# Attention-stage bias preparation: splitting the value bias on GpSimd, with the first group's vector work reordered

A Trainium2 kernel in raw Bass, reviewed for correctness before it was run.

## The reference

~~~python
import numpy as np
import jax
import jax.numpy as jnp
def _softmax(x, axis=-1):
    return jax.nn.softmax(x, axis=axis)
def _gelu(x):
    return jax.nn.gelu(x, approximate=True)
def _silu(x):
    return jax.nn.silu(x)
def _sigmoid(x):
    return jax.nn.sigmoid(x)
def _layernorm(x, axis=-1, eps=1e-05):
    m = jnp.mean(x, axis=axis, keepdims=True)
    v = jnp.var(x, axis=axis, keepdims=True)
    return (x - m) / jnp.sqrt(v + eps)
def _scatter_add(tgt, idx, src, axis=0):
    return tgt.at[idx].add(src)
def _segment_sum(src, seg, n):
    return jax.ops.segment_sum(src, seg, n)
kernel_name = 'mk_hybrid_d1_jaxref_r4_37da21'
def setup_inputs(seed: int=0):
    np.random.seed(seed)
    _w = jnp.asarray
    def _L0_attn_a_setup():
        import jax, jax.numpy as jnp
        import numpy as np
        HEADS = 8
        DIM_HEAD = 64
        SCALE = DIM_HEAD ** (-0.5)
        key = jax.random.key(seed)
        k1, k2, k3, k4 = jax.random.split(key, 4)
        B, N, C = (4, 4096, 256)
        x = jax.random.normal(k1, (B, N, C), dtype=jnp.float32)
        Wqkv = jax.random.normal(k2, (C, DIM_HEAD * 3), dtype=jnp.float32) * C ** (-0.5)
        Wout = jax.random.normal(k3, (DIM_HEAD, C), dtype=jnp.float32) * DIM_HEAD ** (-0.5)
        bout = jax.random.normal(k4, (C,), dtype=jnp.float32) * 0.01
        return {'x': x, 'Wqkv': Wqkv, 'Wout': Wout, 'bout': bout}
    _L0_attn_a_in = _L0_attn_a_setup()
    def _L0_attn_b_setup():
        import jax, jax.numpy as jnp
        import numpy as np
        B, T, C = (4, 512, 256)
        key = jax.random.key(seed)
        ks = jax.random.split(key, 9)
        s = 1.0 / np.sqrt(C)
        return {'x': jax.random.normal(ks[0], (B, T, C), dtype=jnp.float32), 'Wq': jax.random.uniform(ks[1], (C, C), jnp.float32, -s, s), 'bq': jax.random.uniform(ks[2], (C,), jnp.float32, -s, s), 'Wk': jax.random.uniform(ks[3], (C, C), jnp.float32, -s, s), 'bk': jax.random.uniform(ks[4], (C,), jnp.float32, -s, s), 'Wv': jax.random.uniform(ks[5], (C, C), jnp.float32, -s, s), 'bv': jax.random.uniform(ks[6], (C,), jnp.float32, -s, s), 'Wo': jax.random.uniform(ks[7], (C, C), jnp.float32, -s, s), 'bo': jax.random.uniform(ks[8], (C,), jnp.float32, -s, s)}
    _L0_attn_b_in = _L0_attn_b_setup()
    def _L0_ffn_setup():
        import jax, jax.numpy as jnp
        import numpy as np
        from jax.scipy.linalg import expm
        B, S, D, E, K, NROT = (2, 512, 256, 8, 2, 3)
        EPS = 1e-05
        def _gelu(x):
            return jax.nn.gelu(x, approximate=False)
        def _forward(x, ln_gamma, ln_beta, abel_w, abel_b, moe_gate_w, moe_gate_b, ew1, eb1, ew2, eb2, gens, gc_w, gc_b):
            residual = x
            mu = jnp.mean(x, axis=-1, keepdims=True)
            var = jnp.mean((x - mu) ** 2, axis=-1, keepdims=True)
            xn = (x - mu) * jax.lax.rsqrt(var + EPS) * ln_gamma + ln_beta
            abel_out = _gelu(xn @ abel_w + abel_b)
            logits = xn @ moe_gate_w + moe_gate_b
            topw, topi = jax.lax.top_k(logits, K)
            topw = jax.nn.softmax(topw, axis=-1)
            w_dense = jnp.sum(jax.nn.one_hot(topi, E, dtype=xn.dtype) * topw[..., None], axis=-2)
            h = _gelu(jnp.einsum('bsd,edh->ebsh', xn, ew1) + eb1[:, None, None, :])
            eo = jnp.einsum('ebsh,ehd->ebsd', h, ew2) + eb2[:, None, None, :]
            moe_out = jnp.einsum('ebsd,bse->bsd', eo, w_dense)
            for i in range(NROT):
                moe_out = moe_out @ expm(gens[i])
            combined = jnp.concatenate([abel_out, moe_out], axis=-1)
            gate = jax.nn.sigmoid(combined @ gc_w + gc_b)
            mixed = abel_out * (1.0 - gate) + moe_out * gate
            return residual + mixed
        key = jax.random.key(seed)
        ks = jax.random.split(key, 16)
        sc = 0.02
        x = jax.random.normal(ks[0], (B, S, D), jnp.float32)
        ln_gamma = 1.0 + sc * jax.random.normal(ks[1], (D,), jnp.float32)
        ln_beta = sc * jax.random.normal(ks[2], (D,), jnp.float32)
        abel_w = sc * jax.random.normal(ks[3], (D, D), jnp.float32)
        abel_b = sc * jax.random.normal(ks[4], (D,), jnp.float32)
        moe_gate_w = sc * jax.random.normal(ks[5], (D, E), jnp.float32)
        moe_gate_b = sc * jax.random.normal(ks[6], (E,), jnp.float32)
        ew1 = sc * jax.random.normal(ks[7], (E, D, 2 * D), jnp.float32)
        eb1 = sc * jax.random.normal(ks[8], (E, 2 * D), jnp.float32)
        ew2 = sc * jax.random.normal(ks[9], (E, 2 * D, D), jnp.float32)
        eb2 = sc * jax.random.normal(ks[10], (E, D), jnp.float32)
        g = sc * jax.random.normal(ks[11], (NROT, D, D), jnp.float32)
        gens = 0.5 * (g - jnp.swapaxes(g, -1, -2))
        gc_w = sc * jax.random.normal(ks[12], (2 * D, 1), jnp.float32)
        gc_b = sc * jax.random.normal(ks[13], (1,), jnp.float32)
        return dict(x=x, ln_gamma=ln_gamma, ln_beta=ln_beta, abel_w=abel_w, abel_b=abel_b, moe_gate_w=moe_gate_w, moe_gate_b=moe_gate_b, ew1=ew1, eb1=eb1, ew2=ew2, eb2=eb2, gens=gens, gc_w=gc_w, gc_b=gc_b)
    _L0_ffn_in = _L0_ffn_setup()
    _d = {'L0_attn_a_x': _L0_attn_a_in['x'], 'L0_attn_a_Wqkv': _L0_attn_a_in['Wqkv'], 'L0_attn_a_Wout': _L0_attn_a_in['Wout'], 'L0_attn_a_bout': _L0_attn_a_in['bout'], 'L0_attn_b_Wq': _L0_attn_b_in['Wq'], 'L0_attn_b_bq': _L0_attn_b_in['bq'], 'L0_attn_b_Wk': _L0_attn_b_in['Wk'], 'L0_attn_b_bk': _L0_attn_b_in['bk'], 'L0_attn_b_Wv': _L0_attn_b_in['Wv'], 'L0_attn_b_bv': _L0_attn_b_in['bv'], 'L0_attn_b_Wo': _L0_attn_b_in['Wo'], 'L0_attn_b_bo': _L0_attn_b_in['bo'], 'L0_ffn_ln_gamma': _L0_ffn_in['ln_gamma'], 'L0_ffn_ln_beta': _L0_ffn_in['ln_beta'], 'L0_ffn_abel_w': _L0_ffn_in['abel_w'], 'L0_ffn_abel_b': _L0_ffn_in['abel_b'], 'L0_ffn_moe_gate_w': _L0_ffn_in['moe_gate_w'], 'L0_ffn_moe_gate_b': _L0_ffn_in['moe_gate_b'], 'L0_ffn_ew1': _L0_ffn_in['ew1'], 'L0_ffn_eb1': _L0_ffn_in['eb1'], 'L0_ffn_ew2': _L0_ffn_in['ew2'], 'L0_ffn_eb2': _L0_ffn_in['eb2'], 'L0_ffn_gens': _L0_ffn_in['gens'], 'L0_ffn_gc_w': _L0_ffn_in['gc_w'], 'L0_ffn_gc_b': _L0_ffn_in['gc_b']}
    _x0 = _d['L0_attn_a_x']
    _d['L0_attn_a_x'] = jax.random.normal(jax.random.fold_in(jax.random.key(seed), 1), (2, 2048, 256), dtype=_x0.dtype)
    del _x0
    return _d
def reference(L0_attn_a_x, L0_attn_a_Wqkv, L0_attn_a_Wout, L0_attn_a_bout, L0_attn_b_Wq, L0_attn_b_bq, L0_attn_b_Wk, L0_attn_b_bk, L0_attn_b_Wv, L0_attn_b_bv, L0_attn_b_Wo, L0_attn_b_bo, L0_ffn_ln_gamma, L0_ffn_ln_beta, L0_ffn_abel_w, L0_ffn_abel_b, L0_ffn_moe_gate_w, L0_ffn_moe_gate_b, L0_ffn_ew1, L0_ffn_eb1, L0_ffn_ew2, L0_ffn_eb2, L0_ffn_gens, L0_ffn_gc_w, L0_ffn_gc_b):
    def _L0_attn_a_ref(x, Wqkv, Wout, bout):
        import jax, jax.numpy as jnp
        import numpy as np
        HEADS = 8
        DIM_HEAD = 64
        SCALE = DIM_HEAD ** (-0.5)
        B, N, C = x.shape
        h = HEADS
        d = DIM_HEAD // h
        qkv = x @ Wqkv
        q, k, v = jnp.split(qkv, 3, axis=-1)
        to_heads = lambda t: t.reshape(B, N, h, d).transpose(0, 2, 1, 3)
        q = to_heads(q) * SCALE
        k = jax.nn.softmax(to_heads(k), axis=-1)
        v = to_heads(v)
        context = jnp.einsum('bhnd,bhne->bhde', k, v)
        out = jnp.einsum('bhnd,bhde->bhne', q, context)
        out = out.transpose(0, 2, 1, 3).reshape(B, N, h * d)
        return out @ Wout + bout
    def _L0_attn_b_ref(x, Wq, bq, Wk, bk, Wv, bv, Wo, bo):
        import jax, jax.numpy as jnp
        import numpy as np
        B, T, C = (4, 512, 256)
        Bs, Ts, Cs = x.shape
        Q = x @ Wq.T + bq
        K = x @ Wk.T + bk
        V = x @ Wv.T + bv
        scale = 1.0 / jnp.sqrt(jnp.asarray(Cs, x.dtype))
        scores = jnp.einsum('btc,bsc->bts', Q, K) * scale
        causal = jnp.tril(jnp.ones((Ts, Ts), dtype=bool))[None]
        scores = jnp.where(causal, scores, jnp.asarray(-jnp.inf, x.dtype))
        w = jax.nn.softmax(scores, axis=-1)
        out = jnp.einsum('bts,bsc->btc', w, V)
        return out @ Wo.T + bo
    def _L0_ffn_ref(x, ln_gamma, ln_beta, abel_w, abel_b, moe_gate_w, moe_gate_b, ew1, eb1, ew2, eb2, gens, gc_w, gc_b):
        import jax, jax.numpy as jnp
        import numpy as np
        from jax.scipy.linalg import expm
        B, S, D, E, K, NROT = (2, 512, 256, 8, 2, 3)
        EPS = 1e-05
        def _gelu(x):
            return jax.nn.gelu(x, approximate=False)
        def _forward(x, ln_gamma, ln_beta, abel_w, abel_b, moe_gate_w, moe_gate_b, ew1, eb1, ew2, eb2, gens, gc_w, gc_b):
            residual = x
            mu = jnp.mean(x, axis=-1, keepdims=True)
            var = jnp.mean((x - mu) ** 2, axis=-1, keepdims=True)
            xn = (x - mu) * jax.lax.rsqrt(var + EPS) * ln_gamma + ln_beta
            abel_out = _gelu(xn @ abel_w + abel_b)
            logits = xn @ moe_gate_w + moe_gate_b
            topw, topi = jax.lax.top_k(logits, K)
            topw = jax.nn.softmax(topw, axis=-1)
            w_dense = jnp.sum(jax.nn.one_hot(topi, E, dtype=xn.dtype) * topw[..., None], axis=-2)
            h = _gelu(jnp.einsum('bsd,edh->ebsh', xn, ew1) + eb1[:, None, None, :])
            eo = jnp.einsum('ebsh,ehd->ebsd', h, ew2) + eb2[:, None, None, :]
            moe_out = jnp.einsum('ebsd,bse->bsd', eo, w_dense)
            for i in range(NROT):
                moe_out = moe_out @ expm(gens[i])
            combined = jnp.concatenate([abel_out, moe_out], axis=-1)
            gate = jax.nn.sigmoid(combined @ gc_w + gc_b)
            mixed = abel_out * (1.0 - gate) + moe_out * gate
            return residual + mixed
        return _forward(x, ln_gamma, ln_beta, abel_w, abel_b, moe_gate_w, moe_gate_b, ew1, eb1, ew2, eb2, gens, gc_w, gc_b)
    x = L0_attn_a_x
    x = x + _L0_attn_a_ref(_layernorm(x, axis=-1), L0_attn_a_Wqkv, L0_attn_a_Wout, L0_attn_a_bout)
    x = x + _L0_ffn_ref(_layernorm(x, axis=-1), L0_ffn_ln_gamma, L0_ffn_ln_beta, L0_ffn_abel_w, L0_ffn_abel_b, L0_ffn_moe_gate_w, L0_ffn_moe_gate_b, L0_ffn_ew1, L0_ffn_eb1, L0_ffn_ew2, L0_ffn_eb2, L0_ffn_gens, L0_ffn_gc_w, L0_ffn_gc_b)
    x = x + _L0_attn_b_ref(_layernorm(x, axis=-1), L0_attn_b_Wq, L0_attn_b_bq, L0_attn_b_Wk, L0_attn_b_bk, L0_attn_b_Wv, L0_attn_b_bv, L0_attn_b_Wo, L0_attn_b_bo)
    x = x + _L0_ffn_ref(_layernorm(x, axis=-1), L0_ffn_ln_gamma, L0_ffn_ln_beta, L0_ffn_abel_w, L0_ffn_abel_b, L0_ffn_moe_gate_w, L0_ffn_moe_gate_b, L0_ffn_ew1, L0_ffn_eb1, L0_ffn_ew2, L0_ffn_eb2, L0_ffn_gens, L0_ffn_gc_w, L0_ffn_gc_b)
    return x
_drawn_inputs = setup_inputs
def setup_inputs(seed=0):
    import zlib
    import numpy as np
    out = dict(_drawn_inputs(seed))
    spreads = {}
    factors = {'L0_attn_a_bout': 8.0,
     'L0_attn_b_Wq': 8.0,
     'L0_attn_b_bq': 8.0,
     'L0_attn_b_Wk': 8.0,
     'L0_attn_b_bk': 8.0,
     'L0_attn_b_Wv': 8.0,
     'L0_attn_b_bv': 8.0,
     'L0_attn_b_Wo': 8.0,
     'L0_attn_b_bo': 8.0,
     'L0_ffn_ln_gamma': 8.0,
     'L0_ffn_ln_beta': 8.0,
     'L0_ffn_abel_b': 8.0,
     'L0_ffn_moe_gate_w': 7.475,
     'L0_ffn_moe_gate_b': 8.0,
     'L0_ffn_ew1': 7.045,
     'L0_ffn_eb1': 8.0,
     'L0_ffn_ew2': 6.838,
     'L0_ffn_eb2': 8.0,
     'L0_ffn_gens': 8.0,
     'L0_ffn_gc_w': 8.0}
    for name, (base, spread) in spreads.items():
        noise = np.random.default_rng([zlib.crc32(name.encode()), seed]).standard_normal(out[name].shape)
        drawn = base * np.exp(spread * noise) if base else spread * noise
        out[name] = jnp.asarray(drawn.astype(out[name].dtype))
    for name, factor in factors.items():
        out[name] = (out[name] * factor).astype(out[name].dtype)
    return out
~~~

## The kernel before

This version passed the check below.

Parts that the change does not touch are left out, as marked.

~~~python
from collections import namedtuple
from contextlib import ExitStack
import concourse.bass as bass
from concourse import mybir
F32, F32R, BF16, I32 = mybir.dt.float32, mybir.dt.float32r, mybir.dt.bfloat16, mybir.dt.int32
ACT, ALU, AX = mybir.ActivationFunctionType, mybir.AluOpType, mybir.AxisListType
P = 128
EPS = 1e-5
BANK = 512
LOWEST = -3.0e38
Early = namedtuple("Early", "first_rows rows_of choose locate turn raise_ residual route logits rank turn_rows")
Projections = namedtuple("Projections", "sync vector scalar tensor biases")
Stage = namedtuple("Stage", "sync gpsimd vector scalar tensor norm statistics early scattered")
def build(nc, d, out):
    B, N, C = d["L0_attn_a_x"].shape
    HD = d["L0_attn_a_Wout"].shape[0]
    E, _, H = d["L0_ffn_ew1"].shape
    NROT = d["L0_ffn_gens"].shape[0]
    HEADS = 8
    DH = HD // HEADS
    T = B * N
    NT = T // P
    BT = N // P
    KC = C // P
    HC = H // P
    GT = BANK // P
    NG = NT // GT
    SLOTS = 2 * T // P + E - 1
    REGION = T + P
    CW = C + 2
    WORK = 7168
    ROUTE = 669
    SMALL = 5632
    QROW = 32
    DUMPS = 4
    TABLES_AT, LATE_AT = 512, T - 2560
    ctx = ExitStack()
    with ctx:
        def sb(name, shape, dt=F32):
            return ctx.enter_context(nc.sbuf_tensor(name, shape, dt))
        taken = []
        def sem(name):
            taken.append(nc.alloc_semaphore(name))
# ... lines 44 to 48 left out
        def under(name, shape, dt):
            with nc.sbuf_tensor(name, shape, dt) as t:
                return t
        LOWS = 4
# ... lines 53 to 65 left out
        gcb = sb("gcb", [P, 1])
        eb1p = sb("eb1p", [2 * QROW + E, H], BF16)
        eb2p = sb("eb2p", [2 * QROW + E, C], BF16)
        abbp = sb("abbp", [2 * QROW + 1, C + E], BF16)
        vbp = sb("vbp", [2 * QROW + 1, C], BF16)
        sel = sb("sel", [2 * QROW + E, E, P], BF16)
        wa_low = under("wa_low", [P, KC * C], F32)
        wa = sb("wa", [P, KC, C])
# ... lines 74 to 96 left out
        bank = ctx.enter_context(nc.psum_tensor("bank", [P, 8, BANK], F32))
        xg = nc.dram_tensor("slots_in", (E * REGION + P, CW), F32).ap()
        yg = nc.dram_tensor("results", (2 * T + 2 * P * DUMPS, CW), F32).ap()
        low1 = nc.dram_tensor("low1", (E, P, KC * H), F32).ap()
        low2 = nc.dram_tensor("low2", (E, P, HC * C), F32).ap()
        high2 = nc.dram_tensor("high2", (E, P, HC * C), F32).ap()
        xs_out = nc.dram_tensor("residual", (NG, P, GT * C), F32).ap()
        ab_out = nc.dram_tensor("dense", (NG, P, GT * C), F32).ap()
        turning = nc.dram_tensor("rotation", (P, KC * C), F32).ap()
        class Arena:
            def __init__(self, flat):
                self.flat, self.at = flat, 0
            def take(self, *shape, dt=F32, rows=P):
# ... lines 110 to 114 left out
                self.at += w
                assert self.at <= self.flat.shape[1], self.at
                if dt != F32:
                    v = v.bitcast(dt)
# ... lines 119 to 128 left out
        R = flat(xh)[:, 0:KC * C].rearrange("p (c j) -> p c j", c=KC)
        def cols(view, bc):
            return view.unsqueeze(len(view.shape)).to_broadcast(list(view.shape) + [bc])
        HH = HC // 2
        FOLDS = E
# ... lines 134 to 156 left out
        def weights():
# ... lines 158 to 161 left out
            AT = a.take(NROT, KC, C)
            X = a.take(NROT, KC, C)
# ... lines 164 to 177 left out
            STEPS = 24
# ... lines 179 to 204 left out
            POLY = 4
# ... lines 206 to 213 left out
            SMALL_LOADS = 11
            with nc.Block() as block:
# ... lines 216 to 252 left out
                def _(pool):
                    n = 0
                    def then(ins):
                        nonlocal n
                        n += 1
                        ins.then_inc(order, 1)
                        pool.wait_ge(order, n)
                    def select(t, pattern, base, cm, op, fill):
# ... lines 261 to 299 left out
                def _(v):
                    n = 0
                    def then(ins):
                        nonlocal n
                        n += 1
                        ins.then_inc(dve, 1)
                        v.wait_ge(dve, n)
                    def parts(o, src, width, rows):
# ... lines 308 to 410 left out
                def _(act):
# ... lines 412 to 429 left out
                    for q in range(2):
                        act.wait_ge(rot_T, q + 1)
                        copy(act, AT[:, 0], bank[:, 0, :].rearrange("p (c j) -> p c j", c=KC)).then_inc(rot_TS, 1)
                @block.tensor
                def _(pe):
                    def transposed(b, src, m):
# ... lines 436 to 479 left out
                    pe.wait_ge(s_ok, 1)
                    done = NROT * (POLY - 1)
                    s = pe.value_load(sqi[0:1, 0:1], min_val=1, max_val=24)
                    with pe.Fori(0, s) as i:
                        for m in range(NROT):
                            pe.wait_ge(X_ok, i * NROT + (done + m + 1))
                            transposed(m, X[:, m], m).then_inc(sq_T, 1)
                        for m in range(NROT):
                            pe.wait_ge(ET_ok, i * NROT + (m + 1))
                            product(NROT + m, AT[:, m], X[:, m]).then_inc(sq_Y, 1)
                    pe.wait_ge(X_ok, s * NROT + (done + NROT))
                    transposed(0, X[:, 0], 0).then_inc(rot_T, 1)
                    pe.wait_ge(w_ew, 16 * (KC + HC))
# ... lines 493 to 511 left out
                    for c in range(KC):
                        pe.matmul(bank[:, 7, 0:C + E], driftb[:, c, :], abw[:, c, :], start=(c == 0), stop=False)
                    pe.matmul(bank[:, 7, 0:C + E], onesb[0:2 * QROW + 1, :], abbp[:], start=False, stop=True).then_inc(abw_ps, 1)
        def after(eng, semaphore, value):
            if not isinstance(value, int) or value >= 1:
                eng.wait_ge(semaphore, value)
        def projections():
            a = Arena(work[:, LATE_AT:T])
            wq, wk, wv, wo = (a.take(KC, C) for _ in range(4))
            b = Arena(work[:, TABLES_AT:LATE_AT])
            bqc, bvc = b.take(KC), b.take(KC)
            bo, row, rem = b.take(C, rows=1), b.take(C, rows=1), b.take(C, rows=1)
            part = b.take(C, rows=1, dt=BF16)
            woT = wvo
            w_proj, at_ps, at_ok, vb_ok = sem("w_proj"), sem("at_ps"), sem("at_ok"), sem("vb_ok")
            LOADS = 7
            def sync(sp):
                colv = lambda k: d[k].rearrange("(c p) -> p c", p=P)
                for o, k in zip((wq, wk, wv, wo), "qkvo"):
                    sp.dma_start(o, d[f"L0_attn_b_W{k}"].rearrange("(c p) n -> p c n", p=P)).then_inc(w_proj, 16)
                sp.dma_start(bqc, colv("L0_attn_b_bq"), allow_slow_non_contiguous=True).then_inc(w_proj, 16)
                sp.dma_start(bvc, colv("L0_attn_b_bv"), allow_slow_non_contiguous=True).then_inc(w_proj, 16)
                sp.dma_start(bo, d["L0_attn_b_bo"].rearrange("(o n) -> o n", o=1)).then_inc(w_proj, 16)
            def vector(v):
                def then(ins):
                    order.count_one(ins)
                    order.settle(v)
                v.wait_ge(at_ps, 4)
                v.tensor_scalar(qbias[:], bank[:, 5, 0:KC], C ** -0.5, None, ALU.mult).then_inc(vb_ok, 1)
                then(v.tensor_tensor(row, bo, bank[0:1, 4, 0:C], ALU.add))
                then(v.tensor_copy(vbp[0:1, :], row))
                then(v.tensor_tensor(rem, row, vbp[0:1, :], ALU.subtract))
                then(v.tensor_copy(part, rem))
                then(v.tensor_copy(vbp[QROW:QROW + 1, :], part))
                then(v.tensor_tensor(rem, rem, part, ALU.subtract))
                v.tensor_copy(vbp[2 * QROW:2 * QROW + 1, :], rem).then_inc(vb_ok, 1)
                v.wait_ge(vb_ok, 2)
            def scalar(act, between):
                square = lambda b: bank[:, b, :].rearrange("p (c j) -> p c j", c=KC)
                act.wait_ge(at_ps, 1)
                copy(act, woT[:], square(1)).then_inc(at_ok, 1)
                between()
                act.wait_ge(at_ps, 2)
                copy(act, wa[:], square(0), C ** -0.5).then_inc(at_ok, 1)
                act.wait_ge(at_ps, 4)
                copy(act, wvo[:], square(2)).then_inc(at_ok, 1)
                act.wait_ge(at_ok, 3)
            def tensor(pe):
                def product(b, leftT, right):
                    for rc in range(KC):
                        for kc in range(KC):
                            last = pe.matmul(bank[:, b, rc * C:(rc + 1) * C], leftT[:, kc, rc * P:(rc + 1) * P],
# ... lines 564 to 566 left out
                for kc in range(KC):
                    for ic in range(KC):
                        last = pe.transpose(bank[:, 1, kc * C + ic * P:kc * C + (ic + 1) * P],
                                            wo[:, ic, kc * P:(kc + 1) * P], ident[:])
                last.then_inc(at_ps, 1)
                product(0, wq, wk).then_inc(at_ps, 1)
                for j in range(KC):
                    for c in range(KC):
                        pe.matmul(bank[:, 5, j:j + 1], wk[:, c, j * P:(j + 1) * P], bqc[:, c:c + 1],
                                  start=(j == 0 and c == 0), stop=(c == KC - 1), skip_group_check=True)
                pe.wait_ge(at_ok, 1)
                product(2, wv, woT).then_inc(at_ps, 1)
                for c in range(KC):
                    last = pe.matmul(bank[0:1, 4, 0:C], bvc[:, c:c + 1], woT[:, c, :], start=(c == 0), stop=(c == KC - 1))
                last.then_inc(at_ps, 1)
            return Projections(sync, vector, scalar, tensor, vb_ok)
        class Norm:
            def __init__(self, name, arena, ring=2):
                self.ring = ring
                self.st = [arena.take(GT, 6) for _ in range(2)]
                self.sum = [arena.take(GT) for _ in range(ring)]
                self.dif, self.m2, self.var = arena.take(GT), arena.take(GT), arena.take(GT)
                self.args, self.roots_ = arena.take(ring * 2 * GT), arena.take(ring * 2 * GT)
                self.arg, self.root = ([v[:, u * 2 * GT:(u + 1) * 2 * GT].rearrange("p (a t) -> p a t", a=2) for u in range(ring)]
                                       for v in (self.args, self.roots_))
                self.stats_ok, self.sums_ok = sem(name + "_stats"), sem(name + "_sums")
                self.var_ok, self.arg_ok, self.root_ok = sem(name + "_var"), sem(name + "_arg"), sem(name + "_root")
            def statistics(self, v, n, tiles):
                u = n % self.ring
                st, dif, m2, var = self.st[n % 2], self.dif, self.m2, self.var
                for t in range(GT):
                    v.bn_stats(st[:, t, :], tiles[:, t, :]).then_inc(self.stats_ok, 1)
                v.wait_ge(self.stats_ok, GT * (n + 1))
                v.tensor_tensor(self.sum[u], st[:, :, 1], st[:, :, 4], ALU.add).then_inc(self.sums_ok, 1)
                v.tensor_tensor(dif, st[:, :, 1], st[:, :, 4], ALU.subtract).then_inc(self.sums_ok, 1)
                v.tensor_tensor(m2, st[:, :, 2], st[:, :, 5], ALU.add).then_inc(self.sums_ok, 1)
                v.wait_ge(self.sums_ok, 3 * (n + 1))
# ... lines 604 to 614 left out
        class Order:
            def __init__(self, name):
                self.semaphore, self.count = sem(name), 0
            def count_one(self, ins):
                self.count += 1
                ins.then_inc(self.semaphore, 1)
            def settle(self, eng):
                eng.wait_ge(self.semaphore, self.count)
# ... lines 623 to 674 left out
        def context():
# ... lines 676 to 685 left out
            GB = NG // B
            assert B == 2
            fa = Arena(flat(xh)[:, KC * C:])
            ew2T = [fa.take(KC, HH * P) for _ in range(2)]
# ... lines 690 to 697 left out
            FY = (3, 7)
            assert FOLDS == NG
            mix = lambda b: bank[0:HD, 6, C:2 * C] if b == 0 else bank[0:HD, FY[0], 0:C]
            with nc.Block() as block:
                @block.sync
                def _(sp):
                    sp.dma_start(turning, R.rearrange("p c j -> p (c j)")).then_inc(st_high, 16)
# ... lines 705 to 715 left out
                    for k in range(4):
                        sp.wait_ge(st2[k], 16 * FOLDS // 4)
                @block.gpsimd
                def _(pool):
                    nrm.roots(pool, 1)
# ... lines 721 to 727 left out
                def _(v):
# ... lines 729 to 731 left out
                    def rest_first(e):
                        v.wait_ge(high1_ok, KC * (e + 1))
                        after(v, st1[e % 2], 16 * (e // 2))
                        for c in range(KC):
                            v.tensor_tensor(rest1[e % 2][:, c], ew1[:, c, e, :], high1[e % 2][:, c], ALU.subtract).then_inc(rest1_ok, 1)
                    def rest_second(n):
                        e, hs = half(n)
                        v.wait_ge(fold_ok, n + 1)
                        after(v, st2[n % 4], 16 * (n // 4))
                        v.tensor_tensor(rest2[n % 4], bank[:, FY[n % 2], :].rearrange("p (h c) -> p h c", h=HH), ew2[:, hs, e, :],
                                        ALU.subtract).then_inc(rest2_ok, 1)
                    def statistics(g):
                        nrm.statistics(v, g, xs[:, g * GT:(g + 1) * GT, :])
# ... lines 745 to 879 left out
        def mixture(r):
# ... lines 881 to 894 left out
            KEPT = NG + 1 if r == 1 else 2
# ... lines 896 to 899 left out
            RING = 4
            EARLY_GROUPS = 3 if r == 1 else 0
# ... lines 902 to 906 left out
            BYP = GT - 1
# ... lines 908 to 937 left out
            LATE_FOLDS = 2 * E - FOLDS if r == 0 else 0
            ALONG = 3
# ... lines 940 to 960 left out
            LANES = 2 if r == 1 else 1
            scat = [s(f"scattered{k}") for k in range(LANES)]
            GROUP_IN = 16 * 2 * GT
            SCATTERED = GROUP_IN * NG // LANES
            TAILS, TEXP, TROW, DONE, READY = range(1, 6)
            LANDED = READY + r
            SURE = EARLY_GROUPS + 2
# ... lines 968 to 980 left out
            WEIGHTS = 48 if r == 1 else 32
            spilled = [s(f"spilled{k}") for k in range(4)]
            BACK = 32
            RETURNED = ((xs, xs_out), (ab, ab_out)) if r == 1 else ((xs, xs_out),)
# ... lines 985 to 989 left out
            FIRST = 2 * RING - 1
            ROUNDS = 2
            PASS = ROUNDS * RING
            TURNS = (SLOTS - 1 - FIRST) // PASS
            HALF = GT // 2
            assert GT == 4
            TAIL = FIRST + TURNS * PASS
# ... lines 997 to 999 left out
            ORDER = [3, 4, 5, 6, 7, 0, 1, 2] if r == 1 else list(range(NG))
            step_of = {g: p for p, g in enumerate(ORDER)}
            ROUTED = 1 + max(p for p, g in enumerate(ORDER) if g >= EARLY_GROUPS)
            GATED = [0, 1, 5, 6, 7, 2, 3, 4] if r == 1 else list(range(NG))
# ... lines 1004 to 1022 left out
            def statistics(v, g):
                if r == 0:
                    attended(v, g)
                else:
                    nrm.statistics(v, g, xs[:, tiles(g), :])
            def normalise(v, g):
                u, q = g % 2, g % nrm.ring
                v.wait_ge(nrm.root_ok, g + 1)
# ... lines 1031 to 1036 left out
                for t in range(GT):
                    v.tensor_scalar(place[g][:, t, 0:C], xs[:, g * GT + t, :], nrm.root[q][:, 1, t:t + 1],
                                    nb[u][:, 1, t:t + 1], ALU.mult, ALU.add).then_inc(xh_ok, 1)
            def then(v, ins):
                order.count_one(ins)
                order.settle(v)
# ... lines 1043 to 1049 left out
            def choose(v, g):
# ... lines 1051 to 1059 left out
                v.tensor_tensor(cnt[g % 2], oh1, oh2, ALU.add).then_inc(cnt_ok, 1)
                v.tensor_tensor(dtop[:, tiles(g)], m2, m1, ALU.subtract).then_inc(d_ok, 1)
                v.wait_ge(cnt_ok, g + 1)
                csum = found[:, 0]
# ... lines 1064 to 1083 left out
            def vector(v):
# ... lines 1085 to 1090 left out
                def rest_late(n):
# ... lines 1092 to 1094 left out
                    v.tensor_tensor(late_rest[n % 2], bank[:, fold_bank(n), :].rearrange("p (h c) -> p h c", h=HH), ew2[:, hs, e, :],
                                    ALU.subtract).then_inc(rest_ok, 1)
                LATE = {NG - 4: (0,), NG - 3: (1,), NG - 2: (2, 3)} if r == 0 else {NG - 3: (0,), NG - 2: (1,)}
                IN_LOOP = (2, 3, 4) if r == 1 else ()
# ... lines 1099 to 1145 left out
                then(v, v.tensor_scalar(row, row, float(E * REGION), None, ALU.add))
                v.tensor_copy(trow, row).then_inc(tables_ok, 1)
                v.tensor_scalar(done, tincl, float(out_past), None, ALU.add).then_inc(tables_ok, 1)
                def groups_needed():
                    mine_is = texpf[:, 0:RING].unsqueeze(2).to_broadcast([P, RING, E])
# ... lines 1151 to 1194 left out
                def copy_x(j, k, turn):
                    v.wait_ge(xhigh_ok, past + j + 1)
                    since(v, up_ps, j - 1)
                    q = xrT[k % 2]
                    v.scalar_tensor_tensor(f32r(q[:, 1]), bank[:, k % 2, 0:C], 1.0, q[:, 0], ALU.add, ALU.subtract).then_inc(xrT_ok, 1)
                def route_back(j, k, turn):
                    b = k % RING
# ... lines 1202 to 1220 left out
                def step(j, k, turn):
# ... lines 1222 to 1225 left out
                    q = hidT[k % 2]
                    v.tensor_tensor(f32r(q[:, 1]), bank[:, 4 + k % 2, :], q[:, 0], ALU.subtract).then_inc(hidT_ok, 1)
                    if not isinstance(j, int) or j >= 1:
                        results_part(j - 1, (k - 1) % RING, turn if k >= 1 else turn - 1)
# ... lines 1230 to 1248 left out
                def last_tile(g, k):
                    if 0 <= g < NG:
# ... lines 1251 to 1255 left out
                        src = (ab[:, g * GT + t, :], result_row(g, t, 0), result_row(g, t, 1))[k]
                        v.scalar_tensor_tensor(o, src, part, o, ALU.mult, ALU.add).then_inc(last_ok, 1)
                for g in range(NG + 2) if r == 1 else ():
                    u = g % 2
# ... lines 1260 to 1281 left out
                    else:
                        for k in range(3):
                            last_tile(g - 1, k)
                        for h in range(2):
                            whole(g - 2, h)
            def gpsimd(pool):
                for g in range(1, 3) if r == 0 else range(4):
                    nrm.roots(pool, g)
# ... lines 1290 to 1320 left out
            def sync(sp):
# ... lines 1322 to 1330 left out
                def fetch_weights(e):
# ... lines 1332 to 1335 left out
                    else:
                        sp.wait_ge(dn_ps, sp.value_load(done[0:1, e - LOWS:e - LOWS + 1], min_val=out_past, max_val=out_past + SLOTS))
                    sp.dma_start(low1_in[:, e % LOWS].rearrange("p c h -> p (c h)"), low1[e]).then_inc(low_ld, 16)
                    sp.dma_start(low2_in[:, e % LOWS].rearrange("p h c -> p (h c)"), low2[e]).then_inc(low_ld, 16)
# ... lines 1340 to 1342 left out
                EARLY = 2 if r == 0 else 1
# ... lines 1344 to 1421 left out
                for g in range(LOWS - 1):
                    sp.wait_ge(dn_ps, sp.value_load(done[0:1, g + LOWS:g + LOWS + 1], min_val=out_past, max_val=out_past + SLOTS))
                    returned(g)
                if r == 0:
# ... lines 1426 to 1560 left out
            def rank(pe, g):
# ... lines 1562 to 1574 left out
                last.then_inc(rank_ps, 1)
            def tensor(pe):
                def turn_late(n):
                    after(pe, fold_TS, n)
# ... lines 1579 to 1733 left out
            scattered = [(y_st[k], 16 * len(range(k, SLOTS, RING))) for k in range(RING)]
            return Stage(sync, gpsimd, vector, scalar, tensor, nrm, statistics, early, scattered)
        def attention(from_it, after_it):
            x = Arena(flat(xh))
# ... lines 1738 to 1756 left out
            nrm = Norm("b", w)
            assert w.at <= SMALL
            y_ld = [entry_in] + [sem(f"b_results_loaded{k}") for k in range(1, 3)]
            z_ok, ez_ok, gate_ok, x2_ok = sem("b_z"), sem("b_ez"), sem("b_gate"), sem("b_x2")
# ... lines 1761 to 1767 left out
            GB = NG // B
            NR = NT
            EARLY, EARLY_FROM = 3, NR - 4
            chunks = [(n, c) for n in range(NR) for c in range(n % BT // GT + 1)]
            at = {x: k for k, x in enumerate(chunks)}
            tiles = lambda g: slice(g * GT, (g + 1) * GT)
            assert KC * C == BANK and KC == 2
            weights_in = (wa, wvo)
            wlow = (wa_low, wvo_low)
            WA, WVO = range(2)
            QUERIES, WHIGH = 2 * N // (2 * KC * BANK), 4
            def weight(which, part, c, some):
                some = slice(c * C + some.start, c * C + some.stop)
                return wlow[which][:, some] if part else whigh[:, WHIGH + which, some]
            def weighed(n):
                return at[n - 1, (n - 1) % BT // GT] + 1 if n >= 1 else 0
            def blocks(n, c):
                return min(GT, n % BT + 1 - c * GT)
            SWITCH = GB
# ... lines 1787 to 1793 left out
                g, q = n // GT + 1, n % GT
                return (g, q) if g % GB else (None, None)
            def switching(n):
                return n // BT if n % BT == 0 and n >= 1 and n < NR else 0
            def sync(sp):
                y = yg[0:2 * T, :].rearrange("(t p k) c -> p t (k c)", p=P, k=2)
                for g in range(1, NG):
                    k = place(g)
                    if g >= 3:
                        sp.wait_ge(x2_ok, 3 * GT * (2 if g == 3 else g))
                    sp.dma_start(y_at[k].rearrange("p t k c -> p t (k c)"), y[:, tiles(g), :]).then_inc(y_ld[k], 16)
                    sp.dma_start(ab_at[k].rearrange("p t c -> p (t c)"), ab_out[g]).then_inc(y_ld[k], 16)
                for k, many in enumerate((1, NG - 2, 1)):
                    sp.wait_ge(y_ld[k], 32 * many)
            def gpsimd(pool):
                for g in range(NG):
                    nrm.roots(pool, g)
            def vector(v):
                small = order.count_one
                def settled():
                    order.settle(v)
                def gate_in(g):
                    y = y_at[place(g)]
                    v.wait_ge(y_ld[place(g)], 32 * loads(g))
                    small(v.tensor_tensor(zz, y[:, :, :, C], wts[:, tiles(g), :], ALU.mult))
                    settled()
                    small(v.tensor_reduce(z, zz, AX.X, ALU.add))
                    settled()
                    small(v.scalar_tensor_tensor(z, z, gcb[:], zab[:, tiles(g)], ALU.add, ALU.add))
                    settled()
                    v.tensor_scalar(z, z, -87.0, None, ALU.max).then_inc(z_ok, 1)
# ... lines 1825 to 1833 left out
                def gather(g, half):
                    y, a = y_at[place(g)], ab_at[place(g)]
                    some = range(half * GT // 2, (half + 1) * GT // 2)
                    done = 3 * (GT * g + half * GT // 2)
                    for k in range(3):
                        for m, t in enumerate(some):
                            if k >= 1:
                                v.wait_ge(x2_ok, done + (k - 1) * len(some) + m + 1)
                            o = xs[:, g * GT + t, :]
                            src, part = ((a[:, t, :], shut[:, t:t + 1]), (y[:, t, 0, 0:C], gw2[:, t, 0:1]),
                                         (y[:, t, 1, 0:C], gw2[:, t, 1:2]))[k]
                            v.scalar_tensor_tensor(o, src, part, o, ALU.mult, ALU.add).then_inc(x2_ok, 1)
                def statistics(g):
                    v.wait_ge(x2_ok, 3 * GT * (g + 1))
                    nrm.statistics(v, g, xs[:, tiles(g), :])
                def normalise(g):
                    u = g % 2
                    v.wait_ge(nrm.root_ok, g + 1)
# ... lines 1852 to 1857 left out
                def low_keys(g, c):
                    l = g % GB
                    v.wait_ge(khigh_ok, KC * g + c + 1)
                    v.tensor_tensor(f32r(keys[:, l, 1, c]), bank[:, key_bank(g, c), :], keys[:, l, 0, c], ALU.subtract).then_inc(klow_ok, 1)
                def low_queries(g, j):
                    v.wait_ge(qhigh_ok, KC * g + j + 1)
                    v.scalar_tensor_tensor(f32r(queries[:, QUERIES, 1, j]), bank[:, query_bank(g, j), :], qbias[:, j:j + 1], queries[:, QUERIES, 0, j],
                                           ALU.add, ALU.subtract).then_inc(q_ok, 1)
                def low_values(g, h):
                    l, ts = g % GB, slice(h * GT // 2, (h + 1) * GT // 2)
                    v.wait_ge(vhigh_ok, 2 * g + h + 1)
                    v.tensor_tensor(f32r(values[:, l, 1, ts, :].rearrange("p t c -> p (t c)")), bank[:, value_bank(g, h), :],
                                    values[:, l, 0, ts, :].rearrange("p t c -> p (t c)"), ALU.subtract).then_inc(v_ok, 1)
                def low_shares(n, some):
                    for c in range(n % BT // GT + 1)[some]:
# ... lines 1873 to 1875 left out
                        v.tensor_tensor(f32r(shares[:, k % 2, 1, 0:wd]), bank[:, 4 + k % 2, 0:wd], shares[:, k % 2, 0, 0:wd],
                                        ALU.subtract).then_inc(pT_ok, 1)
                def highest(n):
                    i = n % BT
                    v.wait_ge(sc_ps, n + 1)
                    after(v, exp_ok, n - BT + 1)
                    v.tensor_reduce(nmax[:, i:i + 1], psum(0, 4)[:, 0:(i + 1) * P], AX.X, ALU.max, negate=True).then_inc(max_ok, 1)
                def finish(n):
                    i = n % BT
                    v.wait_ge(exp_ok, n + 1)
                    v.reciprocal(rinv[:, i:i + 1], rsum[:, i:i + 1]).then_inc(inv_ok, 1)
                    v.wait_ge(inv_ok, n + 1)
                    v.wait_ge(pv_ok, weighed(n + 1))
                    v.scalar_tensor_tensor(xs[:, n, :], bank[:, 6, n % 2 * C:(n % 2 + 1) * C], rinv[:, i:i + 1], xs[:, n, :],
                                           ALU.mult, ALU.add).then_inc(x3_ok, 1)
                gate_in(0)
                gate_out(0)
                gather(0, 0)
                gather(0, 1)
                statistics(0)
                prepared.vector(v)
                for q in (WA, WVO):
                    v.wait_ge(whigh_ok, q + 1)
                    v.tensor_tensor(f32r(wlow[q][:]), flat(weights_in[q]), whigh[:, WHIGH + q], ALU.subtract).then_inc(wlow_ok, 1)
                gate_in(1)
                normalise(0)
                for c in range(KC):
                    low_keys(0, c)
                gate_out(1)
                gather(1, 0)
                for j in range(KC):
                    low_queries(0, j)
                gather(1, 1)
                for h in range(2):
                    low_values(0, h)
                statistics(1)
                for n in range(NR + 1):
                    g, q = ahead(n)
                    if n >= 1:
                        low_shares(n - 1, slice(0, 2))
                    if EARLY_FROM < n <= EARLY_FROM + EARLY:
# ... lines 1917 to 1956 left out
                    if n < NR and n % GT == 0 and now + 1 < NG:
                        normalise(now + 1)
                    if n < NR and now + 2 < NG:
                        if n % GT == 0:
# ... lines 1961 to 1971 left out
            def scalar(act):
# ... lines 1973 to 1991 left out
                        wd = blocks(n, c) * P
                        copy(act, f32r(shares[:, k % 2, 0, 0:wd]), bank[:, 4 + k % 2, 0:wd]).then_inc(phigh_ok, 1)
                def exponential(n):
                    i = n % BT
                    act.wait_ge(max_ok, n + 1)
                    after(act, pv_ok, weighed(n - 1))
                    after(act, inv_ok, n - BT + 1)
                    act.activation(prob[n % 2][:, 0:(i + 1) * P], psum(0, 4)[:, 0:(i + 1) * P], ACT.Exp,
                                   bias=nmax[:, i:i + 1], accum_out=rsum[:, i:i + 1]).then_inc(exp_ok, 1)
                prepared.scalar(act, lambda: open_gate(0))
                for q in (WA, WVO):
                    copy(act, f32r(whigh[:, WHIGH + q]), flat(weights_in[q])).then_inc(whigh_ok, 1)
                open_gate(1)
                for c in range(KC):
                    high_keys(0, c)
                act.wait_ge(prepared.biases, 1)
                for results_scattered, all_of_them in from_it.scattered:
                    act.wait_ge(results_scattered, all_of_them)
                for j in range(KC):
                    high_queries(0, j)
                for h in range(2):
                    high_values(0, h)
                for n in range(NR + 1):
                    g, q = ahead(n)
                    early = n - EARLY_FROM if EARLY_FROM <= n < EARLY_FROM + EARLY else None
                    if n >= 1:
                        high_shares(n - 1, slice(0, 2))
                    if early is not None:
                        after_it.early.raise_(act, early, 0)
                    if n < NR and n % GT == 1 and n // GT + 2 < NG:
                        open_gate(n // GT + 2)
# ... lines 2023 to 2052 left out
            def tensor(pe):
# ... lines 2054 to 2078 left out
                def value_part(g, h):
# ... lines 2080 to 2083 left out
                    for t in range(h * GT // 2, (h + 1) * GT // 2):
                        o = bank[:, value_bank(g, h), (t % 2) * C:(t % 2 + 1) * C]
                        for c in range(KC):
                            split(o, lambda x: keys[:, g % GB, x, c, t * P:(t + 1) * P],
                                  lambda y: weight(WVO, y, c, slice(0, C)), c == 0, False)
                        last = pe.matmul(o, onesb[0:2 * QROW + 1, :], vbp[:], start=False, stop=True, skip_group_check=True)
                    last.then_inc(v_ps, 1)
                def scores(n):
# ... lines 2092 to 2117 left out
                    for q in range(blocks(n, c)):
                        s = c * GT + q
                        last = split(o, lambda x: shares[:, k % 2, x, q * P:(q + 1) * P], lambda y: values[:, c, y, q, :], s == 0, s == i)
                    last.then_inc(pv_ok, 1)
                def weigh_row(n):
                    turned = n % BT // GT + 1
                    for c in range(turned):
                        weigh(n, c)
                        if c + 2 < turned:
                            turn(n, c + 2)
                prepared.tensor(pe)
                for c in range(KC):
                    key_part(0, c)
                for j in range(KC):
                    query_part(0, j)
                pe.wait_ge(prepared.biases, 2)
                for h in range(2):
                    value_part(0, h)
                for n in range(NR + 1):
                    g, q = ahead(n)
                    early = n - EARLY_FROM if EARLY_FROM <= n < EARLY_FROM + EARLY else None
                    if n >= 1:
                        pe.wait_ge(exp_ok, n)
                        for c in range(min(2, (n - 1) % BT // GT + 1)):
                            turn(n - 1, c)
                        if n == NR:
                            after_it.early.turn_rows(pe, 0)
                    if early is not None:
                        after_it.early.turn(pe, early, 0)
                    if switching(n):
                        for j in range(KC):
# ... lines 2149 to 2177 left out
                    else:
                        weigh_row(n - 1)
            return Stage(sync, gpsimd, vector, scalar, tensor, None, None, None, None)
        weights()
        context()
        release(shared)
        order = Order("v_order")
        loop_sems = {x: sem("loop_" + x) for x in ("spot", "back", "zy", "y", "xrT_ps", "xhigh", "xrT", "up_ps", "hid", "hidT_ps", "hhigh",
                                                   "hidT", "down_ps")}
        prepared = projections()
        first, last = mixture(0), mixture(1)
        middle = attention(first, last)
        with nc.Block() as block:
            @block.sync
            def _(sp):
                first.sync(sp)
                middle.sync(sp)
                last.sync(sp)
            @block.gpsimd
            def _(pool):
                first.gpsimd(pool)
                middle.gpsimd(pool)
                last.gpsimd(pool)
            @block.vector
            def _(v):
                first.vector(v)
                middle.vector(v)
                last.vector(v)
            @block.scalar
            def _(act):
                first.scalar(act)
                middle.scalar(act)
                last.scalar(act)
            @block.tensor
            def _(pe):
                first.tensor(pe)
                middle.tensor(pe)
                last.tensor(pe)
_INS = ["L0_attn_a_x", "L0_attn_a_Wqkv", "L0_attn_a_Wout", "L0_attn_a_bout", "L0_attn_b_Wq", "L0_attn_b_bq",
        "L0_attn_b_Wk", "L0_attn_b_bk", "L0_attn_b_Wv", "L0_attn_b_bv", "L0_attn_b_Wo", "L0_attn_b_bo",
# ... lines 2218 to 2220 left out
def kernel(**inputs):
# ... lines 2222 to 2227 left out
    for name in _INS:
        a = _np.ascontiguousarray(inputs[name])
        arrays[f"in_{name}_dram"] = a
        aps[name] = nc.dram_tensor(f"in_{name}_dram", a.shape, _mybir.dt.from_np(a.dtype), kind="ExternalInput").ap()
    shape = arrays["in_L0_attn_a_x_dram"].shape
    out = nc.dram_tensor("out_0_dram", shape, _mybir.dt.float32, kind="ExternalOutput").ap()
# ... lines 2234 to 2237 left out
~~~

## The change

The Vector queue sits on the critical path as the attention stage starts, and the three-way bf16 split of the folded value bias is a chain of small dependent operations on it. The change leaves only the two PSUM reads, `row` and `qbias`, on Vector and moves the split into `vbp` to GpSimd, chained through `vb_ok`. Consumers now wait for named counts, `QBIAS` and `VBIAS`. Vector also takes the projection biases before `statistics(0)`, and normalises group 0 before gating group 1, so that keys can start sooner.

~~~diff
--- before.py
+++ after.py
@@ -8,9 +8,9 @@
 EPS = 1e-5
 BANK = 512
 LOWEST = -3.0e38
 Early = namedtuple("Early", "first_rows rows_of choose locate turn raise_ residual route logits rank turn_rows")
-Projections = namedtuple("Projections", "sync vector scalar tensor biases")
+Projections = namedtuple("Projections", "sync vector gpsimd scalar tensor biases")
 Stage = namedtuple("Stage", "sync gpsimd vector scalar tensor norm statistics early scattered")
 def build(nc, d, out):
     B, N, C = d["L0_attn_a_x"].shape
     HD = d["L0_attn_a_Wout"].shape[0]
@@ -523,8 +523,9 @@
             bo, row, rem = b.take(C, rows=1), b.take(C, rows=1), b.take(C, rows=1)
             part = b.take(C, rows=1, dt=BF16)
             woT = wvo
             w_proj, at_ps, at_ok, vb_ok = sem("w_proj"), sem("at_ps"), sem("at_ok"), sem("vb_ok")
+            QBIAS, VBIAS = 2, 8
             LOADS = 7
             def sync(sp):
                 colv = lambda k: d[k].rearrange("(c p) -> p c", p=P)
                 for o, k in zip((wq, wk, wv, wo), "qkvo"):
@@ -536,17 +537,25 @@
                 def then(ins):
                     order.count_one(ins)
                     order.settle(v)
                 v.wait_ge(at_ps, 4)
+                v.tensor_tensor(row, bo, bank[0:1, 4, 0:C], ALU.add).then_inc(vb_ok, 1)
                 v.tensor_scalar(qbias[:], bank[:, 5, 0:KC], C ** -0.5, None, ALU.mult).then_inc(vb_ok, 1)
-                then(v.tensor_tensor(row, bo, bank[0:1, 4, 0:C], ALU.add))
-                then(v.tensor_copy(vbp[0:1, :], row))
-                then(v.tensor_tensor(rem, row, vbp[0:1, :], ALU.subtract))
-                then(v.tensor_copy(part, rem))
-                then(v.tensor_copy(vbp[QROW:QROW + 1, :], part))
-                then(v.tensor_tensor(rem, rem, part, ALU.subtract))
-                v.tensor_copy(vbp[2 * QROW:2 * QROW + 1, :], rem).then_inc(vb_ok, 1)
-                v.wait_ge(vb_ok, 2)
+            def gpsimd(pool):
+                done = QBIAS
+                def then(ins):
+                    nonlocal done
+                    done += 1
+                    ins.then_inc(vb_ok, 1)
+                    pool.wait_ge(vb_ok, done)
+                pool.wait_ge(vb_ok, QBIAS)
+                then(pool.tensor_copy(vbp[0:1, :], row))
+                then(pool.tensor_tensor(rem, row, vbp[0:1, :], ALU.subtract))
+                then(pool.tensor_copy(part, rem))
+                then(pool.tensor_copy(vbp[QROW:QROW + 1, :], part))
+                then(pool.tensor_tensor(rem, rem, part, ALU.subtract))
+                pool.tensor_copy(vbp[2 * QROW:2 * QROW + 1, :], rem).then_inc(vb_ok, 1)
+                assert done + 1 == VBIAS
             def scalar(act, between):
                 square = lambda b: bank[:, b, :].rearrange("p (c j) -> p c j", c=KC)
                 act.wait_ge(at_ps, 1)
                 copy(act, woT[:], square(1)).then_inc(at_ok, 1)
@@ -578,9 +587,9 @@
                 product(2, wv, woT).then_inc(at_ps, 1)
                 for c in range(KC):
                     last = pe.matmul(bank[0:1, 4, 0:C], bvc[:, c:c + 1], woT[:, c, :], start=(c == 0), stop=(c == KC - 1))
                 last.then_inc(at_ps, 1)
-            return Projections(sync, vector, scalar, tensor, vb_ok)
+            return Projections(sync, vector, gpsimd, scalar, tensor, [(vb_ok, QBIAS), (vb_ok, VBIAS)])
         class Norm:
             def __init__(self, name, arena, ring=2):
                 self.ring = ring
                 self.st = [arena.take(GT, 6) for _ in range(2)]
@@ -1805,8 +1814,9 @@
                     sp.dma_start(ab_at[k].rearrange("p t c -> p (t c)"), ab_out[g]).then_inc(y_ld[k], 16)
                 for k, many in enumerate((1, NG - 2, 1)):
                     sp.wait_ge(y_ld[k], 32 * many)
             def gpsimd(pool):
+                prepared.gpsimd(pool)
                 for g in range(NG):
                     nrm.roots(pool, g)
             def vector(v):
                 small = order.count_one
@@ -1891,15 +1901,15 @@
                 gate_in(0)
                 gate_out(0)
                 gather(0, 0)
                 gather(0, 1)
+                prepared.vector(v)
                 statistics(0)
-                prepared.vector(v)
                 for q in (WA, WVO):
                     v.wait_ge(whigh_ok, q + 1)
                     v.tensor_tensor(f32r(wlow[q][:]), flat(weights_in[q]), whigh[:, WHIGH + q], ALU.subtract).then_inc(wlow_ok, 1)
+                normalise(0)
                 gate_in(1)
-                normalise(0)
                 for c in range(KC):
                     low_keys(0, c)
                 gate_out(1)
                 gather(1, 0)
@@ -2003,9 +2013,9 @@
                     copy(act, f32r(whigh[:, WHIGH + q]), flat(weights_in[q])).then_inc(whigh_ok, 1)
                 open_gate(1)
                 for c in range(KC):
                     high_keys(0, c)
-                act.wait_ge(prepared.biases, 1)
+                act.wait_ge(*prepared.biases[0])
                 for results_scattered, all_of_them in from_it.scattered:
                     act.wait_ge(results_scattered, all_of_them)
                 for j in range(KC):
                     high_queries(0, j)
@@ -2129,9 +2139,9 @@
                 for c in range(KC):
                     key_part(0, c)
                 for j in range(KC):
                     query_part(0, j)
-                pe.wait_ge(prepared.biases, 2)
+                pe.wait_ge(*prepared.biases[1])
                 for h in range(2):
                     value_part(0, h)
                 for n in range(NR + 1):
                     g, q = ahead(n)
~~~

## The check

The check is the build for the chip, then a run in the instruction-level simulator with its race detector on. The run must end, and the outputs must be finite and agree with the reference within bounds. The ways it can end:

A. it passes
B. a data race: two accesses to the same memory (SBUF, PSUM or DRAM) that nothing orders, a PSUM bank conflict among them
C. a semaphore race: a wait that different increments can meet, or an increment or clear that is not ordered with a wait and can change what the wait sees
D. deadlock or hang: instructions wait on each other for ever, whether the build finds the cycle, the simulator stops, or the run times out
E. NaN or inf turns up in an output or on the way
F. wrong values: finite, but they differ from the reference by more than the check allows
G. a read of memory that was never written or still holds another tile's data, or an access out of bounds
H. the build refuses the kernel: no space, an operand or instruction that the hardware rules do not allow, or a check of the builder such as low-precision accumulation
I. the chip stops the program with an error

## The review, before the run

**Semaphore `vb_ok`.** Vector increments it twice, for `row` and then `qbias`. GpSimd starts with `pool.wait_ge(vb_ok, QBIAS)`, so none of its increments can land before both of Vector's. Its five `then` calls take the count to 3, 4, 5, 6 and 7, and the last copy makes 8. The assertion `done + 1 == VBIAS` reads 7 + 1 == 8 and holds. ScalarE waits for 2, which only the two Vector increments can supply first. TensorE waits for 8, which is the total. The increments form one total order, so no wait can be met by a different set.

**`row`, `rem`, `part`.** `row` is written by Vector and read by GpSimd after count 2. Every dependent GpSimd step waits for its predecessor, including copies from partition 0 to partitions 32 and 64. The Trainium skill's GPSIMD reference warns that consecutive Pool instructions do not synchronise the cores.

**Reuse of their memory, `work[:, 512:1536]`.** The four `KC` words, three rows of 256 and 128 words of `part` total 900 of 1024. Vector no longer waits for the chain, so anything written there early would race.
- `normalise(0)` waits for `root_ok`, which `nrm.roots(pool, 0)` raises after the chain in the Pool queue. All Vector work from there on is therefore behind it.
- Only `statistics(0)` and the two `wlow` subtractions can run beside the chain on Vector. `wlow` lies in `wa_low` and `wvo_low`.
- The norm's buffers come from arena `w`, whose base is not shown. Their `arg` output was already read by Pool beside the old Vector chain, which makes an overlap unlikely.
- ScalarE's `whigh` writes and the first result loads could already run beside the old chain.
- Score probabilities come after TensorE's wait for 8.

**`vbp`.** Pool writes rows 0, 32 and 64. `value_part` reads them after `pe.wait_ge(*prepared.biases[1])`.

**`qbias`.** ScalarE reads it after count 2. Vector's `low_queries` has no direct wait, but it waits for `qhigh_ok`, which ScalarE raises after that wait. The order is transitive.

**PSUM banks 4 and 5.** Vector reads both after `at_ps` 4, the last projection matmul. Vector no longer waits for its own two reads. TensorE's first later work needs `normalise(0)`, which follows them in Vector's queue, and the `turn` banks come after the wait for 8. The old code already relied on in-order Vector completion: ScalarE's wait for 1 had to mean `qbias`, although the later `vbp` copy raised the same semaphore.

**Deadlock.** Pool's chain needs `at_ps` 4, which needs only TensorE, the weight loads and ScalarE's `woT` copy. `statistics(0)` then feeds `roots(0)`, and `roots(0)` feeds `normalise(0)`. `gate_in(1)` now follows `normalise(0)`. ScalarE's `open_gate(1)` waits for that gate, but `normalise(0)` needs nothing from `open_gate(1)`. Key transposes need `normalise(0)`; `high_keys` follows `open_gate(1)`; `low_keys` comes last. There is no cycle.

**`order` counts.** They are taken while the Vector code is emitted, so removing the old `then` calls shifts increments and waits together.

**Legality and numerics.** GpSimd touches only SBUF; both PSUM reads stay on Vector. Output partitions are 0, 32 and 64. The fp32/bf16 subtractions and casts are the same operations as before, and the three-piece split absorbs rounding. The namedtuple's field order matches the returned values, and both visible users of `biases` unpack a pair.

**Least trusted place.** This is the Pool copy from partition 0 to partitions 32 and 64 with fp32-to-bf16 casts in the chain, the copy to 64 among them, followed by the unseen layout of arena `w` against `work`. Neither shows a concrete fault.

Chances: A 87%, B 5%, C 1%, D 2%, E 0.5%, F 1%, G 0.5%, H 2.5%, I 0.5%.

Forecast: A

## The result

The version failed with a data race.

~~~text
RaceCondition: Serialization hazard (Pool instruction with Q7 core 0 writing SBUF partitions 64-79 then Pool instruction with Q7 core 4 writing SBUF partitions 64-79): the earlier instruction is Pool instruction #279 and engine Pool is only synchronized with Pool instructions through #278 when the current instruction issues; two Q7 cores both reading, or both writing, the same 16 SBUF partitions at the same time can corrupt data and hang the Pool engine (seen on trn2 hardware). Make the Pool engine wait for the earlier instruction's completion before it issues the current one.
Earlier instruction:
I-4096 :  PL TensorCopy wait:S[vb_ok]>=7 out=[dt.bfloat16@vbp_set+16384:[[256, 1], [1, 256]]] in=[dt.float32@work_set+1028:[[7168, 1], [1, 256]]]  update:S[vb_ok]++1
Current instruction:
I-4098 :  PL TensorTensor wait:S[b_arg]>=2 out=[dt.float32@work_set+5292:[[7168, 128], [1, 8]]] in=[dt.float32@work_set+5276:[[7168, 128], [1, 8]], dt.float32@mhalf_set:[[8, 128], [0, 8]]] op=AluOpType.pow  update:S[b_root]++1
~~~

## The repair

A later version passed the same check. Against the failing version:

~~~diff
--- before.py
+++ after.py
@@ -547,20 +547,20 @@
                     done += 1
                     ins.then_inc(vb_ok, 1)
                     pool.wait_ge(vb_ok, done)
                 pool.wait_ge(vb_ok, QBIAS)
                 then(pool.tensor_copy(vbp[0:1, :], row))
                 then(pool.tensor_tensor(rem, row, vbp[0:1, :], ALU.subtract))
                 then(pool.tensor_copy(part, rem))
                 then(pool.tensor_copy(vbp[QROW:QROW + 1, :], part))
                 then(pool.tensor_tensor(rem, rem, part, ALU.subtract))
-                pool.tensor_copy(vbp[2 * QROW:2 * QROW + 1, :], rem).then_inc(vb_ok, 1)
-                assert done + 1 == VBIAS
+                then(pool.tensor_copy(vbp[2 * QROW:2 * QROW + 1, :], rem))
+                assert done == VBIAS
             def scalar(act, between):
                 square = lambda b: bank[:, b, :].rearrange("p (c j) -> p c j", c=KC)
                 act.wait_ge(at_ps, 1)
                 copy(act, woT[:], square(1)).then_inc(at_ok, 1)
                 between()
                 act.wait_ge(at_ps, 2)
                 copy(act, wa[:], square(0), C ** -0.5).then_inc(at_ok, 1)
                 act.wait_ge(at_ps, 4)
                 copy(act, wvo[:], square(2)).then_inc(at_ok, 1)
~~~

## Why

The fault lies at the seam between the new Pool chain and the Pool work that follows it. In `gpsimd(pool)` five steps go through `then`, which increments `vb_ok` and makes Pool wait. The counts run 3, 4, 5, 6, 7. The sixth step is bare:

`pool.tensor_copy(vbp[2 * QROW:2 * QROW + 1, :], rem).then_inc(vb_ok, 1)`

It raises `vb_ok` to 8, but Pool never waits for 8. Only TensorE does, with `pe.wait_ge(*prepared.biases[1])`. The attention stage's `gpsimd` then goes straight from `prepared.gpsimd(pool)` to `nrm.roots(pool, g)`.

The tool's numbers fit this. The earlier instruction writes `vbp_set+16384` with rows of 256 elements, and 16384 / 256 = 64, so it is the copy to partition 64. Its source `work_set+1028` is `rem`: 512 + 2 + 2 for `bqc` and `bvc`, then 256 each for `bo` and `row`, gives 1028. Its wait `S[vb_ok]>=7` is the one left by the fifth `then`. That is why Pool is "only synchronized with Pool instructions through #278" while this copy is #279.

The current instruction is the `pow` of norm "b". It waits for `b_arg` to reach 2 and raises `b_root`. The body of `roots` is left out, but the semaphores and the width of 8 = 2 * GT identify it. Its wait concerns the statistics path. Vector raises `vb_ok` twice before `statistics(0)` and waits for nothing from the Pool chain, so `b_arg` says nothing about copy #279.

The two instructions touch different bytes. The conflict is over partitions and cores. The copy reads partition 0 and writes partition 64, so by the message Q7 core 0 writes in partitions 64-79. The `pow` spans 128 partitions, so core 4 writes in partitions 64-79 too. Nothing orders the two cores, so two of them may be writing the same 16 partitions at once.

Of the five earlier steps one also crosses partitions, to partition 32, but each of the five has Pool's own wait behind it.

The version before the change ran the chain on Vector and ended it with `v.wait_ge(vb_ok, 2)`. The rewrite kept the bare last copy and dropped the closing wait.

The repair wraps the last copy in `then`. That adds `pool.wait_ge(vb_ok, 8)` before anything in `roots` can issue. It is a cure: the first write has completed before the second instruction issues, which is what the message asks for. The wait cannot deadlock, since the instruction it waits for stands directly before it and depends only on steps already awaited. `assert done == VBIAS` is bookkeeping, because `done` now counts all six steps. No other line differs, and the later version passed, so for the check this one wait is enough. The counts `QBIAS` and `VBIAS`, the moved `prepared.vector(v)` and the swapped `normalise(0)` and `gate_in(1)` are unchanged by the repair and have nothing to do with the message.

The run does not show whether any value would have come out wrong, since the check stopped at the hazard.

## On a chip

Yes, it could do harm: the tool message says that two Q7 cores writing the same 16 partitions at once can corrupt data and hang the Pool engine, and that this was seen on trn2 hardware. The Trainium skill's GPSIMD Engine Reference supports the ordering half, that one core may start the next Pool instruction while another still writes the previous one's output. Whether these two short instructions would overlap in time on a chip is not shown.

## The review in hindsight

The review missed it and gave B 5%. The step that came nearest is: "`normalise(0)` waits for `root_ok`, which `nrm.roots(pool, 0)` raises after the chain in the Pool queue. All Vector work from there on is therefore behind it." That bullet asks whether Vector's work follows the chain, which the message does not dispute. No step asks whether `roots` itself must wait for the last copy, although the review had itself recalled that consecutive Pool instructions do not synchronise the cores.

It applied that rule only to data dependences: "Every dependent GpSimd step waits for its predecessor". It counted five `then` calls and "the last copy makes 8", so it had seen that the last step was different, but it asked only who waits for 8 and not whether Pool does.

Three printed lines would have shown the open end: the bare `pool.tensor_copy(vbp[2 * QROW:2 * QROW + 1, :], rem).then_inc(vb_ok, 1)`, the assertion after it with no wait, and `prepared.gpsimd(pool)` directly before the `nrm.roots` loop. The deleted `v.wait_ge(vb_ok, 2)` was a further sign.

Its least trusted place did include the copy to partition 64, but it did not ask which core writes there. The exact rule about two cores writing the same 16 partitions comes from the tool message, not from the skill page.

## What to carry to other kernels

When a chain of small operations moves to GpSimd, check its last instruction against the Pool instructions that follow, not only the steps against each other; a semaphore awaited by other engines does not by itself hold Pool back. For each Pool instruction, note which core works and which groups of 16 partitions it reads and writes. If another Pool instruction, earlier or later, uses that group through another core, both reading it or both writing it, and Pool has neither waited for the first of the two nor drained before it issues the second, a wait or an explicit drain is missing, even when no byte is shared.
